# A change to a kernel

A Trainium2 kernel in Tile. Each change is traced through the code before it is run; then its result is given, and at the end why.

## The inputs

From the reference program:

~~~python
kernel_name = 'mk_gnn_preln_d1_gnn_r8_06bf6d'
_drawn_inputs = setup_inputs
def setup_inputs(seed: int=0):
    np.random.seed(seed)
    _w = jnp.asarray
    def _rec_inputs():
        import jax
        import jax.numpy as jnp
        _gk = jax.random.key(seed)
        x = -0.0003713 + 1 * jax.random.normal(jax.random.fold_in(_gk, 1), (12500, 256), jnp.float32)
        _s = jax.random.randint(jax.random.fold_in(_gk, 2), (100000,), 0, 12500, jnp.int32)
        _d = jax.random.randint(jax.random.fold_in(_gk, 3), (100000,), 0, 12500, jnp.int32)
        _loop = jnp.arange(12500, dtype=jnp.int32)
        src = jnp.concatenate([_s, _d, _loop])
        dst = jnp.concatenate([_d, _s, _loop])
        _o = jnp.argsort(dst, stable=True)
        src = src[_o]
        dst = dst[_o]
        edge_type_8 = jax.random.randint(jax.random.fold_in(_gk, 12), (212500,), 0, 8, jnp.int32)
        return (x, src, dst, edge_type_8)
    x, src, dst, edge_type_8 = _rec_inputs()
    def _L0_gnn_setup():
        import jax, jax.numpy as jnp
        import numpy as np
        N_NODES = 6250
        N_EDGES = 100000
        IN_FEAT = 256
        OUT_FEAT = 256
        NUM_RELS = 8
        ALPHA = 0.5
        key = jax.random.key(seed)
        k1, k2, k3, k4, k5, k6 = jax.random.split(key, 6)
        x = jax.random.normal(k1, (N_NODES, IN_FEAT), dtype=jnp.float32)
        edge_index = jax.random.randint(k2, (2, N_EDGES), 0, N_NODES, dtype=jnp.int64)
        edge_type = jax.random.randint(k3, (N_EDGES,), 0, NUM_RELS, dtype=jnp.int64)
        gain = float(np.sqrt(2.0))
        lim_w = gain * float(np.sqrt(6.0 / (IN_FEAT + OUT_FEAT)))
        weight = jax.random.uniform(k4, (NUM_RELS, IN_FEAT, OUT_FEAT), dtype=jnp.float32, minval=-lim_w, maxval=lim_w)
        loop_weight = jax.random.uniform(k5, (IN_FEAT, OUT_FEAT), dtype=jnp.float32, minval=-lim_w, maxval=lim_w)
        h_bias = jnp.zeros((OUT_FEAT,), dtype=jnp.float32)
        return {'edge_index': edge_index, 'x': x, 'edge_type': edge_type, 'weight': weight, 'h_bias': h_bias, 'loop_weight': loop_weight}
    _L0_gnn_all = _L0_gnn_setup()
    _L0_gnn_in = {k: v for k, v in _L0_gnn_all.items() if k in ('weight', 'h_bias', 'loop_weight')}
    del _L0_gnn_all
    return {'x': x, 'src': src, 'dst': dst, 'edge_type_8': edge_type_8, 'L0_gnn_weight': _L0_gnn_in['weight'], 'L0_gnn_h_bias': _L0_gnn_in['h_bias'], 'L0_gnn_loop_weight': _L0_gnn_in['loop_weight']}
def setup_inputs(seed=0):
    import zlib
    import numpy as np
    out = dict(_drawn_inputs(seed))
    spreads = {'L0_gnn_h_bias': (0.0, 0.31)}
    factors = {}
    for name, (base, spread) in spreads.items():
        noise = np.random.default_rng([zlib.crc32(name.encode()), seed]).standard_normal(out[name].shape)
        drawn = base * np.exp(spread * noise) if base else spread * noise
        out[name] = jnp.asarray(drawn.astype(out[name].dtype))
    for name, factor in factors.items():
        out[name] = (out[name] * factor).astype(out[name].dtype)
    return out
~~~

## The kernel

This version passes the check below. Parts that the changes do not touch are left out, as marked.

~~~python
import dataclasses
from contextlib import ExitStack
import concourse.bass as bass
import concourse.tile as tile
from concourse import mybir
from concourse.masks import make_identity, make_lower_triangular
from concourse._compat import with_exitstack
F32 = mybir.dt.float32
BF16 = mybir.dt.bfloat16
I32 = mybir.dt.int32
AF = mybir.ActivationFunctionType
ALU = mybir.AluOpType
AX = mybir.AxisListType
PSUM = bass.MemoryType.PSUM
DRAM = bass.MemoryType.DRAM
SYNC_DEP = mybir.DependencyInfo(mybir.DependencyClass.Sync, mybir.DependencyReason.DATA)
DVE = mybir.EngineType.DVE
P = 128
EPS = 1e-5
ALPHA = 0.5
XG = 4
EDGES = 271
TURN = 16
SPAN = TURN * EDGES
BEFORE = 6
WIDE = 312
SHIFT = 6
LASTS = 22
PLACES = 32
TURNS = 256
NEAR = 8
WIN = 22
REACH = ((0, 13), (0, 22))
GROUP = 128
SLOTS = 6
CLEARED = 3
RING = GROUP * SLOTS
MSGS = 66
AHEAD = 64
QUAD = 4
LEAD = 4
PAIR = 2
LAG = 1
BANKS = 4
DELAY = 6
REST = 3
SOON = 8
BATCH = 4
ROWS = 6
FIRST = 4
LATE = 8
PREP = 232
LOADED = 20
SETTLE = 4
SHARE = 1.15
OVERDUE = 24
REGS = 16
class Plan:
    def __init__(self, N, E):
        U = PAIR * P
        first = P * U
        self.NU = NU = -(-E // U) if E <= first else P + -(-(E - first) // EDGES)
        self.EU = E - (NU - 1) * U if E <= first else E - first - (NU - P - 1) * EDGES
        self.NT = NU * PAIR - (1 if self.EU <= P else 0)
        self.rate = N / E * EDGES
        s = 6.5 * (E / 4) ** 0.5 + EDGES
        lines = [(U, 0), (EDGES, first - P * EDGES)]
        last = (1.05 * EDGES, 1.05 * (first - P * EDGES) - 0.05 * E - 0.8 * EDGES + s)
        self.low = [(a * N / E, (b - s) * N / E) for a, b in [*lines, last]]
        self.high = [(a * N / E, (b + s) * N / E) for a, b in lines]
        self.starts = list(range(0, N, GROUP))
        self.ends = self.starts[1:] + [N]
        self.NG = len(self.starts)
        self.last = [
            min([NU - 1, *(int((e + 2 - b) / a) + 1 for a, b in self.low)]) for e in self.ends]
        self.last[-1] = NU - 1
        self.first = [
            max(0, min(int((s - WIN - 2 - b) / a) for a, b in self.high) - 1) if s else 0
            for s in self.starts]
# ... lines 80 to 84 left out
        self.typed = min([q for q, b in enumerate(self.blocks) if b], default=len(self.blocks))
        assert XG * self.typed >= SLOTS
def general_path(tc, x, src, dst, etype, bias, out, h32, w, wl, ident):
    nc = tc.nc
    N, D = x.shape
    E = src.shape[0]
    KC = D // P
    R = w.shape[2] // D
    with tc.tile_pool(name="gd", bufs=1, space=DRAM) as gd, \
            tc.tile_pool(name="gc", bufs=1) as gc, \
            tc.tile_pool(name="gs", bufs=1) as gs, \
            tc.tile_pool(name="gp", bufs=1, space=PSUM) as gp:
        hx = gd.tile([N * R, D], F32, name="hx")
        acc = gd.tile([N + P, D], F32, name="gacc")
        before = gc.tile([P, P], F32, name="before")
        make_lower_triangular(nc, before, val=1.0, diag=False)
        spare = gc.tile([P, 1], F32, name="spare")
        nc.gpsimd.iota(spare, pattern=[[0, 1]], base=N, channel_multiplier=1,
                       allow_small_or_imprecise_dtypes=True)
        bias_bc = gc.tile([P, D], F32, name="bias_bc")
        nc.sync.dma_start(
            bias_bc, bass.AP(tensor=bias.tensor, offset=bias.offset, ap=[[0, P], [1, D]]))
        def at(a, start, n):
            return a[start : start + n] if isinstance(start, int) else a[bass.ds(start, n)]
        def nodes(d0, n):
            hr = gs.tile([P, D], F32, name="g_hr")
            nc.sync.dma_start(hr[:n], at(h32, d0, n))
            xr = gs.tile([P, D], F32, name="g_xr")
            nc.sync.dma_start(xr[:n], at(x, d0, n))
            pt = gp.tile([P, KC, P], F32, name="g_pt")
            for c in range(KC):
                nc.tensor.transpose(pt[:, c, :n], hr[:n, c * P : (c + 1) * P], ident[:n, :n])
            ht = gs.tile([P, KC, P], F32, name="g_ht")
            nc.vector.tensor_copy(ht[:, :, :n], pt[:, :, :n])
            ph = gp.tile([P, D], F32, name="g_ph")
# ... lines 120 to 124 left out
            hs = gs.tile([P, R, D], F32, name="g_hs")
            for r in range(R):
                pr = gp.tile([P, D], F32, name="g_pr")
# ... lines 128 to 134 left out
        def edges(e0, n):
            column = [[1, n], [1, 1]]
            c = {}
            for name, a in (("s", src), ("d", dst), ("t", etype)):
                i = gs.tile([P, 1], I32, name=f"g_{name}")
                nc.sync.dma_start(i[:n], at(a, e0, n).rearrange("(p q) -> p q", q=1))
                c[name] = gs.tile([P, 1], F32, name=f"g_{name}f")
                nc.vector.tensor_copy(c[name][:n], i[:n])
            row = gs.tile([P, P], I32, name="g_row")
            nc.sync.dma_start(row[:n, :n], at(dst, e0, n).unsqueeze(0).to_broadcast([n, n]))
            same = gs.tile([P, P], F32, name="g_same")
            nc.vector.tensor_copy(same[:n, :n], row[:n, :n])
            nc.vector.tensor_scalar(same[:n, :n], same[:n, :n], c["d"][:n], None, op0=ALU.is_equal)
            earlier = gs.tile([P, P], F32, name="g_earlier")
            nc.vector.tensor_mul(earlier[:n, :n], same[:n, :n], before[:n, :n])
            moved = gs.tile([P, 1], F32, name="g_moved")
            nc.vector.tensor_reduce(moved[:n], earlier[:n, :n], AX.X, ALU.max)
            away = gs.tile([P, 1], F32, name="g_away")
            nc.vector.tensor_sub(away[:n], spare[:n], c["d"][:n])
            nc.vector.tensor_mul(away[:n], away[:n], moved[:n])
            to = gs.tile([P, 1], I32, name="g_to")
            nc.vector.tensor_add(to[:n], away[:n], c["d"][:n])
            of = gs.tile([P, 1], I32, name="g_of")
            nc.vector.scalar_tensor_tensor(
                of[:n], c["s"][:n], float(R), c["t"][:n], op0=ALU.mult, op1=ALU.add)
            m = gs.tile([P, D], F32, name="g_m")
# ... lines 161 to 163 left out
            ps = gp.tile([P, D], F32, name="g_ps")
            nc.tensor.matmul(ps[:n], same[:n, :n], m[:n], start=True, stop=True)
            ss = gs.tile([P, D], F32, name="g_ss")
# ... lines 167 to 189 left out
):
    nc = tc.nc
    N, D = x.shape
    E = src.shape[0]
    R = weight.shape[0]
    KC = D // P
    C = R * max(n for _, n in REACH)
    assert KC * R * WIN <= 512
    plan = Plan(N, E)
    NT = plan.NT
    U = PAIR * P
    NU = plan.NU
    EU = plan.EU
    NB = -(-NU // P)
    TB, SB = (R - 1).bit_length(), SHIFT
# ... lines 205 to 208 left out
    dram = ctx.enter_context(tc.tile_pool(name="dram", bufs=1, space=DRAM))
    h32 = dram.tile([N, D], F32, name="h32")
    const = ctx.enter_context(tc.tile_pool(name="const", bufs=1))
    ident = const.tile([P, P], F32, name="ident")
    eps = const.tile([P, 1], F32, name="eps")
    ones = const.tile([P, 1], F32, name="ones")
    w = const.tile([P, KC, R * D], F32, name="w")
    wl = const.tile([P, KC, D], F32, name="wl")
    low = const.tile([P, NB], F32, name="low")
    high = const.tile([P, NB], F32, name="high")
    counts = const.tile([P, NB], F32, name="counts")
    line = const.tile([P, XG * GROUP], F32, name="line")
    ones_b = const.tile([P, P], BF16, name="ones_b")
    zero = const.tile([P, 1], F32, name="zero")
    steps = const.tile([P, 1], F32, name="steps")
    most = const.tile([P, 1], F32, name="most")
    limit = const.tile([P, 1], F32, name="limit")
    flag = const.tile([1, 1], I32, name="flag")
    NK = -(-N // RING)
    wraps = const.tile([P, NK], F32, name="wraps")
    def place_of(t):
        u, i = divmod(t, PAIR)
        half = 0 if PAIR * u + 1 == NT else PAIR - 1 - i
        return u // P, half, u % P
    with ExitStack() as main:
        ring = main.enter_context(tc.tile_pool(name="ringp", bufs=1))
        acc = ring.tile([P, KC, R, RING + 2 * WIN], F32, name="acc")
        ep = main.enter_context(tc.tile_pool(name="ep", bufs=1))
        rowp = main.enter_context(tc.tile_pool(name="rowp", bufs=ROWS))
        idx = main.enter_context(tc.tile_pool(name="idx", bufs=2))
        cols = main.enter_context(tc.tile_pool(name="cols", bufs=2))
        small = main.enter_context(tc.tile_pool(name="small", bufs=4))
        msgs = main.enter_context(tc.tile_pool(name="msgs", bufs=MSGS // PAIR))
        ohs = main.enter_context(tc.tile_pool(name="ohs", bufs=2 + LEAD // QUAD))
        early = main.enter_context(tc.tile_pool(name="early", bufs=1))
        marks = main.enter_context(tc.tile_pool(name="marks", bufs=1))
        selves = main.enter_context(tc.tile_pool(name="selves", bufs=SLOTS + 1))
        types = main.enter_context(tc.tile_pool(name="types", bufs=2))
        ps_e = main.enter_context(tc.tile_pool(name="ps_e", bufs=1, space=PSUM))
        banks = [ps_e.tile([P, 512], F32, name=f"ps{i}") for i in range(BANKS)]
        ps_c = main.enter_context(tc.tile_pool(name="ps_c", bufs=1, space=PSUM))
        fixed = ps_c.tile([P, 512], F32, name="fixed")
# ... lines 251 to 253 left out
        ps_d = main.enter_context(tc.tile_pool(name="ps_d", bufs=1, space=PSUM))
        pt = ps_d.tile([P, 512], F32, name="pt")
        ps_o = main.enter_context(tc.tile_pool(name="ps_o", bufs=1, space=PSUM))
        outs = [ps_o.tile([P, 2, D], F32, name=f"po{i}") for i in range(2)]
        msg, oh, offsets, kind = {}, {}, {}, {}
        firsts, stops, loops, marked, typed, gidx, col = {}, {}, {}, {}, {}, {}, {}
        added, zeroed = {}, {}
        state = {"h32": None}
        runs = {}
        def in_run(kind, i, last):
            name, count = runs.get(kind, (None, 0))
            key = f"{kind}{count}"
            if last:
                if name is not None:
                    tc.declare_fence(i.ins, group=key)
                runs[kind] = (None, count + 1)
            else:
                tc.no_tile_sem_insts.add(i.ins.name)
                tc.add_to_no_dep_group(key, i.ins)
                runs[kind] = (key, count)
            return i
        def load_indices(b):
            nat = {name: ep.tile([P, WIDE + 1], I32, name=f"nat_{name}") for name in "std"}
# ... lines 277 to 281 left out
            rows_ = min(P, NU - b * P)
            first = P * U + (b - 1) * P * EDGES
            begins = [first + r * EDGES - BEFORE for r in range(rows_)]
            full = sum(e + WIDE + 1 <= E for e in begins)
            spans = [first + k * SPAN for k in range(-(-rows_ // TURN))]
            nat["spans"] = small.tile([P, 2], I32, name="spans")
            if b == NB - 1:
# ... lines 289 to 309 left out
        def turned(got, cols, to):
            def turn():
                for i in range(PAIR):
                    half = slice(i * P, (i + 1) * P)
                    in_run("turns", nc.tensor.transpose(
                        pt[:, half], got[cols][:, half], ident), i == PAIR - 1)
            return [lambda: shared(
                turn, [(2, lambda: nc.vector.tensor_copy(to(), pt[:, :U]))])]
        def work_tile(got, name, tag, dtype=F32):
            got[name] = ep.tile(
                [P, U if tag == 3 else WIDE], dtype, tag=f"work{tag}", name=name)
            return got[name]
        def core(got, name):
            return got[name][:, BEFORE : BEFORE + EDGES]
        def compacted(got, bit, bits, n):
            def step(k):
                m = work_tile(got, "moves", 5, I32)[:, :n]
                nc.vector.tensor_single_scalar(
                    m, packed[:, :n], 1 << (bit + k), op=ALU.bitwise_and)
                nc.vector.copy_predicated(
                    packed[:, : n - (1 << k)], m[:, 1 << k :], packed[:, 1 << k : n])
            return [lambda k=k: step(k) for k in range(bits)]
        def sources(b, got):
            if b == 0:
                def copy():
                    nc.vector.tensor_copy(work_tile(got, "sf", 2)[:, :U], got["s"][:, :U])
                return [copy, *turned(
                    got, "sf", lambda: gidx.setdefault(b, idx.tile([P, U], I32, name="gidx")))]
            def rises():
                nc.vector.tensor_tensor(
                    work_tile(got, "rise", 0), got["d"][:, 1:], got["d"][:, :WIDE], op=ALU.subtract)
            def spans():
                got["from_"] = small.tile([P, 1], F32, name="from_")
                nc.vector.tensor_tensor(got["from_"], got["spans"][:, 0:1], steps, op=ALU.add)
                got["kept"] = small.tile([P, 1], F32, name="kept")
                nc.vector.tensor_tensor(
                    got["kept"], got["spans"][:, 0:1], got["spans"][:, 1:2], op=ALU.subtract)
                nc.vector.tensor_scalar(
                    got["kept"], got["kept"], most, limit if b == NB - 1 else float(U),
                    op0=ALU.add, op1=ALU.min)
            def stays():
                nc.vector.tensor_scalar(
                    work_tile(got, "stay", 1), got["rise"], 0.0, None, op0=ALU.is_equal)
                firsts[b] = small.tile([P, 1], F32, name="firsts")
                nc.vector.tensor_copy(firsts[b], got["d"][:, BEFORE : BEFORE + 1])
            def shifts():
                nc.vector.scalar_tensor_tensor(
                    work_tile(got, "code", 2), got["d"][:, :WIDE], got["from_"], got["stay"],
                    op0=ALU.subtract, op1=ALU.mult)
            def codes():
                nc.vector.scalar_tensor_tensor(
                    got["code"], got["code"], float(R), got["t"][:, :WIDE], op0=ALU.mult, op1=ALU.add)
            def packs():
                nc.vector.scalar_tensor_tensor(
                    packed, got["s"][:, :WIDE], float(1 << (TB + SB)), got["code"],
                    op0=ALU.mult, op1=ALU.add)
            def unpacks():
                nc.vector.tensor_single_scalar(
                    work_tile(got, "from", 5, I32)[:, :U], packed[:, :U], TB + SB,
                    op=ALU.logical_shift_right)
                nc.vector.tensor_scalar(
                    work_tile(got, "sf", 2)[:, :U], got["from"][:, :U], 0.0, float(N - 1),
                    op0=ALU.max, op1=ALU.min)
                nc.vector.tensor_single_scalar(
                    work_tile(got, "rest", 3, I32)[:, :U], packed[:, :U], (1 << (TB + SB)) - 1,
                    op=ALU.bitwise_and)
            return [rises, spans, stays, shifts, codes, packs, *compacted(got, TB, SB, WIDE), unpacks,
                    *turned(got, "sf", lambda: gidx.setdefault(b, idx.tile([P, U], I32, name="gidx")))]
        def last_edges(b, got):
            if b == 0:
                return []
            def selves_():
                nc.vector.tensor_tensor(
                    work_tile(got, "same", 5)[:, :EDGES], core(got, "s"), core(got, "d"),
                    op=ALU.is_equal)
            def ends():
                nc.vector.scalar_tensor_tensor(
                    work_tile(got, "end", 2)[:, :EDGES], core(got, "rise"), 1.0, got["same"][:, :EDGES],
                    op0=ALU.is_equal, op1=ALU.mult)
            def moves():
                nc.vector.scalar_tensor_tensor(
                    core(got, "rise"), core(got, "d"), firsts[b], line[:, :EDGES],
                    op0=ALU.subtract, op1=ALU.subtract)
            def codes():
                nc.vector.scalar_tensor_tensor(
                    core(got, "rise"), core(got, "rise"), -2.0 * R, core(got, "t"),
                    op0=ALU.mult, op1=ALU.add)
            def packs():
                nc.vector.scalar_tensor_tensor(
                    packed[:, :EDGES], core(got, "rise"), 1.0, got["end"][:, :EDGES],
                    op0=ALU.add, op1=ALU.mult)
            def number():
                got["ends"] = small.tile([P, 1], F32, name="number")
                nc.vector.tensor_reduce(got["ends"], got["end"][:, :EDGES], AX.X, ALU.add)
                stops[b] = small.tile([P, 1], F32, name="ends")
                nc.vector.tensor_tensor(stops[b], firsts[b], got["ends"], op=ALU.add)
            def kept():
                nc.vector.tensor_single_scalar(
                    work_tile(got, "kinds", 5, I32)[:, :LASTS], packed[:, :LASTS], 2 * R - 1,
                    op=ALU.bitwise_and)
                loops[b] = small.tile([P, 2, PLACES + LASTS], BF16, name="loops")
                nc.vector.memset(loops[b][:, 0, LASTS:PLACES], 0.0)
                nc.vector.scalar_tensor_tensor(
                    loops[b][:, 0, :LASTS], line[:, :LASTS], got["ends"], got["kinds"][:, :LASTS],
                    op0=ALU.is_lt, op1=ALU.mult)
            def begins():
                at = small.tile([P, LASTS], I32, name="at")
                nc.vector.tensor_scalar(at, line[:, :LASTS], firsts[b], None, op0=ALU.add)
                nc.vector.tensor_single_scalar(at, at, TURNS - 1, op=ALU.bitwise_and)
                nc.vector.tensor_copy(loops[b][:, 0, PLACES:], at)
                nc.vector.tensor_scalar(
                    loops[b][:, 1, :], loops[b][:, 0, :], -1.0, None, op0=ALU.mult)
            return [selves_, ends, moves, codes, packs, number,
                    *compacted(got, TB + 1, (EDGES - 1).bit_length(), EDGES), kept, begins]
        def columns(b, got):
            halves = [(slice(i * P, (i + 1) * P), o, n)
                      for i, (o, n) in enumerate(REACH if b < NB - 1 else ((0, WIN), (0, WIN)))]
            def bases():
                if b == 0:
                    got["first"] = got["d"][:, 0:1]
                else:
                    up = small.tile([P, 1], I32, name="up")
                    nc.vector.tensor_single_scalar(
                        up, got["rest"][:, 0:1], TB, op=ALU.logical_shift_right)
                    got["first"] = small.tile([P, 1], F32, name="first")
                    nc.vector.tensor_tensor(got["first"], up, got["from_"], op=ALU.add)
                got["base"] = small.tile([P, 1], F32, name="base")
# ... lines 437 to 439 left out
            def plain():
                nc.vector.tensor_scalar(
                    work_tile(got, "col", 2)[:, :U], got["d"][:, :U], got["base"], None,
                    op0=ALU.subtract)
            def plain_from():
                work_tile(got, "there", 1)
                for h, o, _ in halves:
                    nc.vector.tensor_scalar(
                        got["there"][:, h], got["col"][:, h], float(o), None, op0=ALU.is_ge)
            def plain_to():
                for h, o, n in halves:
                    nc.vector.scalar_tensor_tensor(
                        got["there"][:, h], got["col"][:, h], float(o + n), got["there"][:, h],
                        op0=ALU.is_lt, op1=ALU.mult)
            def plain_typed():
                nc.vector.scalar_tensor_tensor(
                    got["col"][:, :U], got["col"][:, :U], float(R), got["t"][:, :U],
                    op0=ALU.mult, op1=ALU.add)
            def plain_final():
                for h, o, _ in halves:
                    nc.vector.scalar_tensor_tensor(
                        got["col"][:, h], got["col"][:, h], float(1 - R * o), got["there"][:, h],
                        op0=ALU.add, op1=ALU.mult)
            def plain_sum():
                nc.vector.tensor_reduce(
                    counts[:, b : b + 1], got["there"][:, :U], AX.X, ALU.add)
            def offs():
                off = small.tile([P, 1], F32, name="off")
                nc.vector.tensor_tensor(off, got["from_"], got["base"], op=ALU.subtract)
                got["add"] = small.tile([P, PAIR], F32, name="add")
                for i, (_, o, _) in enumerate(halves):
                    nc.vector.tensor_scalar(
                        got["add"][:, i : i + 1], off, float(R), float(1 - R * o),
                        op0=ALU.mult, op1=ALU.add)
            def fits():
                fit = got["fit"] = small.tile([P, 1], F32, name="fit")
# ... lines 476 to 478 left out
                far = small.tile([P, 4], F32, name="far")
                nc.vector.tensor_tensor(far[:, 0:1], got["first"], got["base"], op=ALU.subtract)
# ... lines 481 to 490 left out
            def there():
                nc.vector.tensor_scalar(
                    work_tile(got, "there", 1)[:, :U], line[:, :U], got["kept"], None, op0=ALU.is_lt)
            def moved():
                work_tile(got, "col", 2)
                for i, (h, _, _) in enumerate(halves):
                    nc.vector.tensor_scalar(
                        got["col"][:, h], got["rest"][:, h], got["add"][:, i : i + 1], 0.0,
                        op0=ALU.add, op1=ALU.max)
            def to():
                for h, _, n in halves:
                    nc.vector.scalar_tensor_tensor(
                        got["there"][:, h], got["col"][:, h], float(n * R), got["there"][:, h],
                        op0=ALU.is_le, op1=ALU.mult)
            def final():
                nc.vector.tensor_tensor(
                    got["col"][:, :U], got["col"][:, :U], got["there"][:, :U], op=ALU.mult)
            def valid():
                nc.vector.tensor_scalar(
                    got["there"][:, :U], got["col"][:, :U], 0.0, None, op0=ALU.is_gt)
            def sum_():
                got["valid"] = small.tile([P, 1], F32, name="valid")
                nc.vector.tensor_reduce(got["valid"], got["there"][:, :U], AX.X, ALU.add)
            def all_():
                nc.vector.scalar_tensor_tensor(
                    got["valid"], got["ends"], float(LASTS), got["valid"], op0=ALU.min, op1=ALU.add)
                nc.vector.tensor_tensor(
                    counts[:, b : b + 1], got["valid"], got["fit"], op=ALU.mult)
            if b == 0:
                return [
                    bases, plain, plain_from, plain_to, plain_typed, plain_final, plain_sum, *turned(
                        got, "col", lambda: col.setdefault(b, cols.tile([P, U], F32, name="cols")))]
            return [bases, offs, fits, there, moved, to, final, valid, sum_, all_,
                    *turned(got, "col", lambda: col.setdefault(b, cols.tile([P, U], F32, name="cols")))]
        def places(b, got):
            def wraps_():
                got["wrapped"] = small.tile([P, NK], F32, name="wrapped")
                nc.vector.tensor_scalar(
                    got["wrapped"], wraps, got["base"][:, 0:1], None, op0=ALU.is_lt)
            def turns():
                got["turns"] = small.tile([P, 1], F32, name="turns")
                nc.vector.tensor_reduce(got["turns"], got["wrapped"], AX.X, ALU.add)
            def position():
                got["pos"] = small.tile([P, 1], F32, name="pos")
                nc.vector.scalar_tensor_tensor(
                    got["pos"], got["turns"], float(-RING), got["base"][:, 0:1],
                    op0=ALU.mult, op1=ALU.add)
            def turn():
                nc.tensor.transpose(pt[0:1, :P], got["pos"], ident)
            def keep():
                place[b] = small.tile([1, P], I32, name="offs")
                nc.vector.tensor_copy(place[b], pt[0:1, :P])
            return [wraps_, turns, position, lambda: shared(turn, [(2, keep)], wait=SETTLE)]
        def verdict(got):
            def count():
                got["count"] = small.tile([P, 1], F32, name="count")
                nc.vector.tensor_reduce(got["count"], counts, AX.X, ALU.add)
            def total():
                nc.tensor.matmul(pt[0:1, 0:1], got["count"], ones, start=True, stop=True)
            def differs():
                nc.vector.tensor_scalar(flag, pt[0:1, 0:1], float(E), None, op0=ALU.not_equal)
            def compare():
                shared(total, [(2, differs)], wait=SETTLE)
            def load():
                state["general"] = nc.values_load(flag[0:1, 0:1], min_val=0, max_val=1)
            return [count, compare, load]
        place = {}
        jobs, active, writes, background = [], [], [], []
        done = {"norm": 0, "weights": False, "late": [], "tile": None, "free": 0, "step": False}
        def shared(first, then, ready=lambda: True, wait=0):
            if done["tile"] is None:
                first()
                for _, f in then:
                    f()
                return
            jobs.append((first, list(then), ready, done["tile"] + wait, done["step"]))
        def advance(t):
            if active:
                at, f, _ = active[0]
                if t is None and writes:
                    writes.pop(0)[2]()
                elif (t is None or at <= t) and not writes:
                    active.pop(0)
                    f()
                    if not active:
                        done["free"] = done["tile"] + 2
                return
            for k, (first, then, ready, at, of_step) in enumerate(jobs):
                if ready() and (t is None or max(at, done["free"]) <= t):
                    jobs.pop(k)
                    first()
                    active.extend((done["tile"] + d, f, of_step) for d, f in then)
                    return
        def step():
            while held():
                advance(None)
            done["step"] = True
            background.pop(0)[1]()
            done["step"] = False
        def held():
            return any(j[-1] for j in active) or any(j[-1] for j in jobs)
        def prepare(b):
            got = {}
            return [
                lambda: got.update(load_indices(b)), *sources(b, got), *last_edges(b, got),
                *columns(b, got), *places(b, got), *(verdict(got) if b == NB - 1 else [])]
        pieces = []
        for d in range(0, N, XG * P):
# ... lines 599 to 602 left out
        def rows_of(a, i):
            d, k, n = pieces[i]
            return a[d : d + k * n].rearrange("(k p) d -> p k d", p=n)
        bunch = []
        def moments(rows_, n, then):
            if not bunch:
                bunch.append(small.tile([P, 2 * BATCH, 6], F32, name="stats"))
                if n < P:
                    nc.vector.memset(bunch[0], 0.0)
            stats = bunch[0]
            for row in rows_:
                k = sum(len(r) for r, _, _ in bunch[1:])
                in_run("stats", nc.vector.bn_stats(stats[:n, k, :], row), row is rows_[-1])
                bunch.append(([row], n, None))
            bunch.append(([], n, then))
        def close():
            if not bunch:
                return []
            stats, parts = bunch[0], bunch[1:]
# ... lines 622 to 625 left out
            both = small.tile([P, 2 * BATCH, 3], F32, name="both")
            nc.vector.tensor_tensor(both[:, :k, :], halves[:, :, 0, :], halves[:, :, 1, :], op=ALU.add)
            spread = small.tile([P, 2 * BATCH], F32, name="spread")
# ... lines 629 to 633 left out
            rstd = small.tile([P, 2 * BATCH], F32, name="rstd")
            nc.scalar.activation(rstd[:, :k], spread[:, :k], AF.Sqrt, bias=eps, scale=1.0 / D)
            shift = small.tile([P, 2 * BATCH], F32, name="shift")
            def after():
                nc.vector.reciprocal(rstd[:, :k], rstd[:, :k])
                nc.vector.scalar_tensor_tensor(
                    shift[:, :k], both[:, :k, 1], -0.5, rstd[:, :k], op0=ALU.mult, op1=ALU.mult)
                for j, (row, n) in enumerate(rows_):
                    nc.scalar.activation(
                        row, row, AF.Relu, bias=shift[:n, j : j + 1], scale=rstd[:n, j : j + 1])
                for _, _, then in parts:
                    if then is not None:
                        then()
            return [after]
        xts = {}
        def load_rows(i):
            if i < len(pieces):
                _, k, n = pieces[i]
                xts[i] = rowp.tile([P, XG, D], F32, tag="rows", name="xt")
                nc.sync.dma_start(xts[i][:n, :k, :], rows_of(x, i))
        def norm_rows(i):
            d, k, n = pieces[i]
            xt = xts.pop(i)
            def rest():
                nc.sync.dma_start(rows_of(h32, i), xt[:n, :k, :])
                load_rows(i + ROWS - 2)
            moments([xt[:n, j, :] for j in range(k)], n, rest)
        def gather(t):
            if t % PAIR == 0:
                both = msgs.tile([P, PAIR, D], F32, name="msg")
# ... lines 664 to 667 left out
            else:
                kind[t] = "h" if state["h32"] is not None and t >= state["h32"] + LATE else "x"
            table = {"h": h32, "x": x}[kind[t]]
            b, i, u = place_of(t)
# ... lines 672 to 675 left out
        def onehots(t):
            n = min(QUAD, NT - t)
            o = ohs.tile([P, QUAD // PAIR, PAIR, C], F32, tag="oh", name="oh")
# ... lines 679 to 688 left out
            for i in range(n):
                oh[t + i] = o[:, i // PAIR, place_of(t + i)[1], :]
                made[t + i] = j.ins.name
        def load_offsets(u0):
            n = min(REGS, NU - u0)
            b, q = divmod(u0, P)
            _, vals = nc.values_load_multi_w_load_instructions(
                place[b][0:1, q : q + n], engines=[DVE], min_val=0, max_val=RING - 1,
                skip_runtime_bounds_check_because="clamped to the ring where it is computed")
            for i, v in enumerate(vals):
                offsets[u0 + i] = v
        def edge_sums(t):
            m, o = msg.pop(t), oh.pop(t)
            if t % PAIR == 0:
                bank = banks[t // PAIR % BANKS]
# ... lines 704 to 706 left out
            width = R * (REACH[0][1] if i and t // (PAIR * P) < NB - 1 else WIN)
            end = t == NT - 1 or i == PAIR - 1
            free = added.get(t // PAIR - BANKS)
            if i == 0 and free is not None and latest["pe"] is not None:
                tc.add_manual_dep(latest["pe"], free.name, SYNC_DEP, reason="bank is free")
            if i == 0 and latest["pe"] is not None:
                tc.add_manual_dep(latest["pe"], made[t], SYNC_DEP, reason="one-hots are made")
            for c in range(KC):
# ... lines 715 to 717 left out
                in_run("sums", j, end and c == KC - 1)
            latest["pe"] = j.ins
            return ps
        sums = {}
        latest, made = {"pe": None}, {}
        order = RING + WIN
        def add_sums(u, ps):
            a = acc[:, :, :, bass.ds(offsets.pop(u), WIN)]
            a = dataclasses.replace(a, dep_tracking_offset=order)
            ps = ps.rearrange("p c (d r) -> p c r d", r=R)
            i = nc.vector.tensor_tensor(a, a, ps, op=ALU.add)
            added[u] = i.ins
            for g in range(1, plan.NG):
                if plan.first[g] == u:
                    while plan.first[g] and (g, "slot") not in zeroed:
                        advance(None)
                    assert not plan.first[g] or (g, "slot") in zeroed
                    for k in [k for k in zeroed if k[0] == g or k[1] == "wrap"]:
                        tc.add_manual_dep(
                            i.ins, zeroed.pop(k).name, SYNC_DEP, reason="columns are empty")
        def clear(g):
            s0 = g % SLOTS * GROUP
            a = acc[:, :, :, s0 : s0 + GROUP].rearrange("p c r d -> p (c r) d")
            i = nc.scalar.activation(a, zero.unsqueeze(2).to_broadcast([P, KC * R, GROUP]), AF.Copy)
            zeroed[g, "slot"] = i.ins
        def turn_nodes(g, pool, written=None):
            n = plan.ends[g] - plan.starts[g]
            pst = pt[:, : KC * P].rearrange("p (c d) -> p c d", c=KC)
            def turn():
                rows_ = got["h", g // XG][:, g % XG, :]
                for c in range(KC):
                    in_run("turns", nc.tensor.transpose(
                        pst[:, c, :n], rows_[:n, c * P : (c + 1) * P], ident[:n, :n]), c == KC - 1)
            def keep():
                got["self", g] = pool.tile([P, KC, GROUP], F32, name="self_t")
                i = nc.scalar.activation(got["self", g][:, :, :n], pst[:, :, :n], AF.Copy)
                if written:
                    tc.add_manual_dep(
                        i.ins, written[0].name, SYNC_DEP, reason="one reader at a time")
            return turn, keep, pst
        def begin(g):
            n = plan.ends[g] - plan.starts[g]
            q, k = divmod(g, XG)
            written = []
            turn, keep, pst = turn_nodes(g, selves, written)
            s0 = g % SLOTS * GROUP
            def own(r):
                of = typed[q][:, k * GROUP : k * GROUP + n].unsqueeze(1).to_broadcast([P, KC, n])
                i = nc.vector.scalar_tensor_tensor(
                    acc[:, :, r, s0 : s0 + n], of, float(r + 1), pst[:, :, :n],
                    op0=ALU.is_equal, op1=ALU.mult)
                in_run("own", i, r == R - 1)
                if r == R - 1:
                    zeroed[g, "slot"] = i.ins
                    written.append(i.ins)
            def write():
                for r in range(R):
                    writes.append((g, 0.42, lambda r=r: own(r)))
            shared(turn, [(2, write), (2, keep)], lambda: q in typed)
        def mark(q):
            while any(b not in loops for b in plan.blocks[q]):
                step()
            marked[q] = []
            for k, b in enumerate(plan.blocks[q]):
                m = marks.tile([P, 2, XG * GROUP], BF16, tag=f"mark{k}", name="mark")
                for i, edge in enumerate((firsts[b], stops[b])):
                    in_run("marks", nc.vector.tensor_scalar(
                        m[:, i, :], line, edge, float(-plan.starts[XG * q]),
                        op0=ALU.subtract, op1=ALU.is_ge), b == plan.blocks[q][-1] and i == 1)
                marked[q].append((b, m))
        def find_types(q):
            def find():
                parts = [(b, m, i) for b, m in marked.pop(q) for i in range(2)]
                for b, m, i in parts:
                    in_run("types", nc.tensor.matmul(
                        pt[: PLACES + LASTS], loops[b][:, i, :], m[:, i, :],
                        start=(b, m, i) == parts[0], stop=(b, m, i) == parts[-1]),
                        (b, m, i) == parts[-1])
            def kinds_of():
                of = marks.tile([P, 2, XG * GROUP], BF16, tag="mark0", name="of")
                nc.vector.tensor_tensor(
                    of[:LASTS, 0, :].rearrange("p (h n) -> p h n", n=TURNS),
                    pt[PLACES : PLACES + LASTS, :].rearrange("p (h n) -> p h n", n=TURNS),
                    line[PLACES : PLACES + LASTS, :TURNS].unsqueeze(1).to_broadcast(
                        [LASTS, XG * GROUP // TURNS, TURNS]), op=ALU.is_equal)
                nc.vector.tensor_tensor(
                    of[:LASTS, 1, :], of[:LASTS, 0, :], pt[:LASTS, :], op=ALU.mult)
                marked[q] = of[:LASTS, 1, :]
            shared(find, [(2, kinds_of)])
            def spread():
                nc.tensor.matmul(pt, ones_b[:LASTS], marked.pop(q), start=True, stop=True)
            def types_of():
                typed[q] = types.tile([P, XG * GROUP], BF16, name="types")
                nc.scalar.activation(typed[q], pt, AF.Copy)
            shared(spread, [(1, types_of)], lambda: q in marked, wait=SETTLE)
        got = {}
        def load_groups(name, table, q):
            if XG * q >= plan.NG:
                return
            d0, d1 = plan.starts[XG * q], plan.ends[min(plan.NG, XG * (q + 1)) - 1]
            full, rest = divmod(d1 - d0, P)
            rows_ = got[name, q] = rowp.tile([P, XG, D], F32, tag="rows", name=f"{name}r")
            if full:
                nc.sync.dma_start(
                    rows_[:, :full, :],
                    table[d0 : d0 + full * P].rearrange("(k p) d -> p k d", p=P))
            if rest:
                nc.sync.dma_start(rows_[:rest, full, :], table[d0 + full * P : d1])
        def group_ahead(g):
            q, k = divmod(g, XG)
            def load(q):
                load_groups("x", x, q)
                if q < plan.typed:
                    load_groups("h", h32, q)
# ... lines 832 to 835 left out
                def turned_nodes():
                    turn, keep, _ = turn_nodes(g, early)
                    shared(turn, [(1, keep)])
# ... lines 839 to 842 left out
        def wrap(g):
            i = nc.vector.tensor_add(
                acc[:, :, :, 0:WIN], acc[:, :, :, 0:WIN], acc[:, :, :, RING : RING + WIN])
            tc.add_manual_dep(i.ins, added[plan.last[g]].name, SYNC_DEP, reason="sums complete")
            nc.vector.memset(acc[:, :, :, RING : RING + WIN], 0.0)
        def group_work(g):
# ... lines 849 to 851 left out
            def product(r, c):
# ... lines 853 to 864 left out
                if (r, c) == (R, 0) and g < 2:
                    tc.add_manual_dep(i.ins, done["bias"], SYNC_DEP, reason="one engine at a time")
                if r < R and first_dep[0]:
                    first_dep[0] = False
                    tc.add_manual_dep(i.ins, added[plan.last[g]].name, SYNC_DEP, reason="sums complete")
# ... lines 870 to 894 left out
            def last():
                done["late"].append((done["tile"] + REST, finish))
# ... lines 897 to 902 left out
        with tc.manual_schedule():
# ... lines 904 to 908 left out
            iota_i = marks.tile([P, XG * GROUP], I32, tag="mark0", name="iota_i")
            nc.gpsimd.iota(iota_i, pattern=[[1, XG * GROUP]], base=0, channel_multiplier=0)
            tid = small.tile([P, NB], I32, name="tid")
# ... lines 912 to 923 left out
            for bound, lines in ((low, plan.low), (high, plan.high)):
                whole = small.tile([P, NB], I32, name="whole")
                f = small.tile([P, NB], F32, name="bound_f")
                nc.vector.tensor_scalar(f, tid, *lines[0], op0=ALU.mult, op1=ALU.add)
                for a, b in lines[1:]:
                    other = small.tile([P, NB], F32, name="bound_o")
# ... lines 930 to 934 left out
            turn = small.tile([P, 1], I32, name="turn")
# ... lines 936 to 952 left out
            def load_weights():
                bias_in = got["bias"] = rowp.tile([P, XG, D], F32, tag="rows", name="biasr")[:, 0, :]
                nc.sync.dma_start(
                    bias_in, bass.AP(tensor=bias.tensor, offset=bias.offset, ap=[[0, P], [1, D]]))
                for c in range(KC):
                    nc.sync.dma_start(
                        w[:, c, :].rearrange("p (r o) -> p r o", r=R),
                        weight[:, c * P : (c + 1) * P, :].rearrange("r p o -> p r o"))
                    nc.sync.dma_start(wl[:, c, :], loop_weight[c * P : (c + 1) * P, :])
            def scale_weights():
                for o in outs:
                    i = nc.vector.tensor_copy(o[:, 1, :], got["bias"])
                done["bias"] = i.ins.name
                for c in range(KC):
                    nc.scalar.mul(w[:, c, :], w[:, c, :], scale)
                    nc.scalar.mul(wl[:, c, :], wl[:, c, :], loop_scale)
                done["weights"] = True
            def norms_end(t):
                state["h32"] = t + AHEAD
                load_weights()
                background.append((t + 6, scale_weights))
                background.sort(key=lambda a: a[0])
            def blocks_ahead(t):
                for b in range(1, NB):
                    if t == max(0, U * b - PREP):
                        for k, f in enumerate(prepare(b)):
                            background.append((t + (LOADED + k if k else 0), f))
                        background.sort(key=lambda a: a[0])
            def batch(t):
                ts = [t + i for i in range(BATCH) if kind.get(t + i) == "x"]
                if ts:
                    moments([msg[i] for i in ts], P, None)
                return close()
# ... lines 986 to 1006 left out
            for t in range(NT):
# ... lines 1008 to 1038 left out
                ps = edge_sums(t)
                while late and late[0][0] <= t:
                    late.pop(0)[1]()
                    credit -= 0.83
                advance(t)
                while writes and credit > 0:
                    _, cost, f = writes.pop(0)
                    credit -= cost
                    f()
                if active:
                    advance(t)
                if not active:
                    advance(t)
                while (background and background[0][0] <= t and not held()
                       and (credit > 0 or background[0][0] <= t - OVERDUE)):
                    step()
                    credit -= 0.65
                budget = total = 0.0
                for _, until, c, _ in queue:
                    total += c
                    budget = max(budget, total / max(1, until - t) + 1e-9)
                while queue and (budget > 0 and t >= queue[0][0] or t >= queue[0][1]):
                    _, _, c, f = queue.pop(0)
                    budget -= c
                    f()
                if t % PAIR == PAIR - 1 or t == NT - 1:
                    waiting.append((t // PAIR, ps))
                while waiting and (len(waiting) > LAG or t == NT - 1):
                    u, ps = waiting.pop(0)
                    add_sums(u, ps)
                    while (next_group < plan.NG and plan.last[next_group] <= u
                           and (done["weights"] or (NT <= 400 and done["norm"] == len(pieces)))):
                        g = next_group
                        while background and NT <= 400:
                            step()
                        until = PAIR * (plan.first[g + SLOTS] - 3) - REST if g + SLOTS < plan.NG else NT - 1
                        ready = t + max(0, min(DELAY, NT - 1 - t - 2 * DELAY))
                        if g >= plan.NG - SOON:
                            ready = min(ready, t + 1)
                        until = max(ready, min(until, ready + int(GROUP / plan.rate * PAIR)))
                        if g >= plan.NG - SOON:
                            until = min(until, ready + DELAY)
                        if g and g % SLOTS == 0:
                            wrap(g)
                        work = [] if g else group_ahead(0)
                        work += group_work(g)
                        if g + 1 < plan.NG:
                            work[-8:-8] = group_ahead(g + 1)
                        for c, f in work:
                            queue.append((ready, until, c, f))
                        next_group += 1
            while background:
                step()
            while queue or late:
                if late:
                    late.pop(0)[1]()
                else:
                    queue.pop(0)[3]()
    with tc.If(state["general"]):
        general_path(tc, x, src, dst, etype, bias, out, h32, w, wl, ident)
_INS = ['x', 'src', 'dst', 'edge_type_8', 'L0_gnn_weight', 'L0_gnn_h_bias', 'L0_gnn_loop_weight']
def kernel(**inputs):
# ... lines 1101 to 1107 left out
    for name in _INS:
        a = _np.ascontiguousarray(inputs[name])
        arrays[f"in_{name}_dram"] = a
        args.append(nc.dram_tensor(f"in_{name}_dram", a.shape, _mybir.dt.from_np(a.dtype), kind="ExternalInput").ap())
    shape = tuple(inputs["x"].shape)
    args.append(nc.dram_tensor("out_0_dram", shape, _mybir.dt.float32, kind="ExternalOutput").ap())
# ... lines 1114 to 1118 left out
~~~

## The check

Each version is built for the chip and then run in the instruction-level simulator with its race detector on. The run must end, and the outputs must be finite and agree with the reference within bounds. A version can fail by a data race, a semaphore race, a deadlock, NaN or inf, wrong values, a read of memory that it has not written, or a refusal by the build. The simulator fills memory that was never written with NaN and refuses most reads of bytes that still belong to an earlier tile. Tile gives a tile its slot at its first write; tiles of one tag take their slots in the order in which the code first writes them, while other ready work may be reordered; a deadlock over slots is found when the kernel is built.

## Change 1, to the kernel above

~~~diff
--- before.py
+++ after.py
@@ -52,6 +52,7 @@
 PREP = 232
 LOADED = 20
 SETTLE = 4
+ROOM = 5
 SHARE = 1.15
 OVERDUE = 24
 REGS = 16
@@ -314,7 +315,7 @@
                     in_run("turns", nc.tensor.transpose(
                         pt[:, half], got[cols][:, half], ident), i == PAIR - 1)
             return [lambda: shared(
-                turn, [(2, lambda: nc.vector.tensor_copy(to(), pt[:, :U]))])]
+                turn, [(2, lambda: nc.vector.tensor_copy(to(), pt[:, :U]))], wait=SETTLE)]
         def work_tile(got, name, tag, dtype=F32):
             got[name] = ep.tile(
                 [P, U if tag == 3 else WIDE], dtype, tag=f"work{tag}", name=name)
@@ -551,9 +552,7 @@
                 nc.vector.tensor_scalar(flag, pt[0:1, 0:1], float(E), None, op0=ALU.not_equal)
             def compare():
                 shared(total, [(2, differs)], wait=SETTLE)
-            def load():
-                state["general"] = nc.values_load(flag[0:1, 0:1], min_val=0, max_val=1)
-            return [count, compare, load]
+            return [count, compare]
         place = {}
         jobs, active, writes, background = [], [], [], []
         done = {"norm": 0, "weights": False, "late": [], "tile": None, "free": 0, "step": False}
@@ -573,7 +572,7 @@
                     active.pop(0)
                     f()
                     if not active:
-                        done["free"] = done["tile"] + 2
+                        done["free"] = done["tile"] + ROOM
                 return
             for k, (first, then, ready, at, of_step) in enumerate(jobs):
                 if ready() and (t is None or max(at, done["free"]) <= t):
@@ -722,19 +721,19 @@
         latest, made = {"pe": None}, {}
         order = RING + WIN
         def add_sums(u, ps):
+            empty = []
+            for g in range(1, plan.NG):
+                if plan.first[g] == u:
+                    while plan.first[g] and (g, "slot") not in zeroed:
+                        advance(None)
+                    empty += [zeroed.pop(k) for k in [k for k in zeroed if k[0] == g]]
             a = acc[:, :, :, bass.ds(offsets.pop(u), WIN)]
             a = dataclasses.replace(a, dep_tracking_offset=order)
             ps = ps.rearrange("p c (d r) -> p c r d", r=R)
             i = nc.vector.tensor_tensor(a, a, ps, op=ALU.add)
             added[u] = i.ins
-            for g in range(1, plan.NG):
-                if plan.first[g] == u:
-                    while plan.first[g] and (g, "slot") not in zeroed:
-                        advance(None)
-                    assert not plan.first[g] or (g, "slot") in zeroed
-                    for k in [k for k in zeroed if k[0] == g or k[1] == "wrap"]:
-                        tc.add_manual_dep(
-                            i.ins, zeroed.pop(k).name, SYNC_DEP, reason="columns are empty")
+            for j in empty:
+                tc.add_manual_dep(i.ins, j.name, SYNC_DEP, reason="columns are empty")
         def clear(g):
             s0 = g % SLOTS * GROUP
             a = acc[:, :, :, s0 : s0 + GROUP].rearrange("p c r d -> p (c r) d")
@@ -1089,6 +1088,9 @@
                         next_group += 1
             while background:
                 step()
+            while held():
+                advance(None)
+            state["general"] = nc.values_load(flag[0:1, 0:1], min_val=0, max_val=1)
             while queue or late:
                 if late:
                     late.pop(0)[1]()
~~~

### Trace

1. The hunks, in the diff's order.
 - `ROOM = 5` is a new constant.
 - `turned` gets `wait=SETTLE` on its `pt` transposes.
 - `verdict` drops `load`; `count` and `compare` remain.
 - `done["free"]` moves from tile+2 to tile+ROOM, which spaces all users of the `pt` bank.
 - `add_sums` waits for `zeroed` before it builds the add on `acc`. It collects the instructions in `empty` and attaches the deps afterwards. The assert and the `"wrap"` clause go.
 - After the tile loop, `while held(): advance(None)` and then the `values_load` of `flag`.

2. Sizes. N=12500 and E=212500, so `first` = 128*256 = 32768. NU = 128 + ceil(179732/271) = 128 + 664 = 792. EU = 179732 - 663*271 = 59, which is at most 128, so NT = 1583 and NB = 7. `plan.rate` = 15.94 nodes a unit, so a group of 128 spans about 8 units or 16 tiles, and four groups span 64 tiles.

3. `turned` with a wait. Could a later background step overwrite the transposes' source before they are emitted? `sf`, `code`, `end` and `col` share tag `work2` in `ep` with bufs=1. A shared job made inside `step` carries `of_step` True. The tile loop steps only under `not held()`. `step` itself begins with `while held(): advance(None)`, and `advance(None)` ignores both `at` and `done["free"]`. So the `sf` transposes and the copy into `gidx` are emitted before `selves_` and `ends` run. `mark` also reaches background work only through `step`. The wait cannot reorder users of `work2`.

4. Block 0. Where `done["tile"]` is None, `shared` returns before reading `wait`, so no `None + 4` is formed. The jobs list is not used there.

5. Does a block still finish in time? For b=1 preparation starts at tile 256-232 = 24 and its steps begin at 44. `sources` has 6 + 6 + 1 + 1 = 14 steps, so `gidx` is asked for near tile 58. A gather 64 tiles ahead wants it near 192. The whole list is about 47 steps, ending near tile 91 plus queueing. Three step-made jobs at 25 tiles each would still end near 170, and the places come into use near 224. For b=6 the start is 1304 and the verdict follows near 1375 to 1450, far below 1583. The consuming lines in gather and onehots are left out, but the margin is large.

6. `ROOM`. A begin job runs thus: `turn` at t, `write` at t+2, eight `own` writes by credit, then `keep`; the next job may start 5 tiles after that rather than 2. Per 64 tiles there are four begins (7 each plus write time w), find (7), spread (6) and about 0.75 block jobs (5): 46 + 4w, against 26 + 4w before. With w near 3 this is 58, under 64 but closer. What if the jobs fall behind? A late begin reaches `add_sums` with `(g, "slot")` absent, which is the next step.

7. The forced path. Old order: the add is emitted, then `advance(None)` may emit `own` on the same Vector queue, and the add depends on it. With the order as written, which `tc.manual_schedule()` keeps, and strict FIFO on VectorE, as the Trainium skill's PSUM page states, that add would wait on an instruction behind it. New order: `while plan.first[g] and (g, "slot") not in zeroed: advance(None)` runs first, then `i = nc.vector.tensor_tensor(a, a, ps, op=ALU.add)`. Every `own` lies ahead of the add, so the longer spacing cannot form that cycle.

8. Can the forced loop spin for ever? With None, `advance` empties `writes`, then `active`, then takes the first ready job. Begin needs `q in typed`, which `types_of` sets after `spread`, which needs `q in marked`. A pending chain therefore drains in order. It spins only if begin or find was never queued, or if the slot is one that `clear` fills and `clear` has not run. The calls of begin and find sit in the partly left-out group_work. Their queue limit is at most `PAIR * (plan.first[g + SLOTS] - 3) - REST`, that is 2*first-9, while `add_sums(first)` comes near 2*first+3. Neither number depends on ROOM.

9. Are the deps still complete? `empty += [zeroed.pop(k) ...]` takes keys with `k[0] == g`, and each is attached with `SYNC_DEP` after the add exists. That matters because `dep_tracking_offset=order` points tracking at columns 790 onward, so slot ordering rests on these manual deps. The lost clause is `k[1] == "wrap"`. The printed writers of `zeroed` are `clear` and `own`, both with `"slot"`; `wrap` is printed whole and stores nothing. No edge is lost among the printed lines. `offsets.pop(u)` still happens once, and `added[u]` is set before its later readers; nothing that `advance` calls in the printed code reads it.

10. Shared `pt` reads. `keep` on ScalarE takes its dep on `written[0]`. In `advance`, `keep` can pop only with `writes` empty, so `own(7)` has already appended. The two engines stay apart on the bank, in the forced path too.

11. Tag `mark0`, bufs=1: could a delayed `spread(q)` be emitted after `mark(q+1)` rewrites the slot? The forced begin of a group in q pulls find and spread first. By the plan's bounds its slack is roughly 30 tiles, while one `mark` comes about 64 tiles after the last. The exact call points are left out; the estimate leaves room. `types` (2) and `selves` (7) are allocated later than before, not earlier.

12. The flag. `differs` writes `flag` in a step-made job. After the loop, `while background: step()` leaves at most that job, and `while held(): advance(None)` emits it before `nc.values_load(flag[0:1, 0:1], ...)`. `flag` is in `const`, so it stays live. `state["general"]` is set before `tc.If`, and the printed code reads it nowhere earlier. Remaining `queue` and `late` work follows on the engines without needing the load.

13. Weighing. The riskiest place is the rearranged wait for `zeroed` under heavier job spacing. It is closed by running `advance(None)` before the add is emitted and attaching `empty` after. What remains possible is a slot or job-timing stall in left-out call points (D). The forecast is a pass.

Verdict before the run: it passes the check (chance of passing: 84 in 100).

### Result

The version passed the check. It also gave the right result on a Trainium2 chip.

## Why change 1 passed

A near version deadlocked:

~~~text
DeadlockException: Deadlock detected!
Tile msg_5203 (needed by I-5206, InstDMACopy from kernel.py::672) is waiting for a slot of tag 'msg' (without tag= or offset=, a tile's tag is its name) of pool 'msgs' (bufs=33); all of that tag's slots are held by msg_4458, msg_4476, msg_4498, msg_4518, msg_4542, msg_4559, msg_4577, msg_4632, msg_4656, msg_4674, msg_4697, msg_4715, msg_4733, msg_4753, msg_4771, msg_4787, msg_4807, msg_4826, msg_4846, msg_4871, msg_4893, msg_4913, msg_4935, msg_4988, msg_5016, msg_5039, msg_5074, msg_5095, msg_5113, msg_5131, msg_5155, msg_5171, msg_5189.
[cut]
~~~

From that version to this one:

~~~diff
--- before.py
+++ after.py
@@ -722,4 +722,10 @@
         order = RING + WIN
         def add_sums(u, ps):
+            empty = []
+            for g in range(1, plan.NG):
+                if plan.first[g] == u:
+                    while plan.first[g] and (g, "slot") not in zeroed:
+                        advance(None)
+                    empty += [zeroed.pop(k) for k in [k for k in zeroed if k[0] == g]]
             a = acc[:, :, :, bass.ds(offsets.pop(u), WIN)]
             a = dataclasses.replace(a, dep_tracking_offset=order)
@@ -727,12 +733,6 @@
             i = nc.vector.tensor_tensor(a, a, ps, op=ALU.add)
             added[u] = i.ins
-            for g in range(1, plan.NG):
-                if plan.first[g] == u:
-                    while plan.first[g] and (g, "slot") not in zeroed:
-                        advance(None)
-                    assert not plan.first[g] or (g, "slot") in zeroed
-                    for k in [k for k in zeroed if k[0] == g or k[1] == "wrap"]:
-                        tc.add_manual_dep(
-                            i.ins, zeroed.pop(k).name, SYNC_DEP, reason="columns are empty")
+            for j in empty:
+                tc.add_manual_dep(i.ins, j.name, SYNC_DEP, reason="columns are empty")
         def clear(g):
             s0 = g % SLOTS * GROUP
~~~

The fragile place is the forced path in `add_sums`. When a group's first unit arrives before its slot has been written, `advance(None)` emits the remaining jobs on the spot, and among them `own`, which runs on VectorE.

In the near version `nc.vector.tensor_tensor(a, a, ps, op=ALU.add)` was emitted first, and `advance(None)` could then put `own` behind it. `tc.add_manual_dep(i.ins, zeroed.pop(k).name, ...)` made the add wait for that later instruction. `tc.manual_schedule()` keeps the written order on VectorE, and VectorE's queue is strict FIFO (a skill page), so the add holds the engine and waits for work behind it.

The message shows the far end: all 33 slots of `msg` are held and a gather needs another. The likely chain, whose links the message does not print, is that the stuck add keeps its bank, `edge_sums` makes a later matmul wait through `added.get(t // PAIR - BANKS)`, and the messages are never consumed.

In the passing version the loop over `plan.first[g] == u` stands before the add, so every forced `own` precedes it, and `empty` keeps the instructions until `i` exists. The kernel before the change had the old order too; there the shorter spacing, `done["tile"] + 2`, likely let each begin finish before its first unit, so the loop had nothing to emit.

The trace in hindsight. The forecast was right. Step 7 decided it: it names the add waiting on an `own` behind it in a FIFO queue and the new order that removes this, which is the near version's fault. Nothing that the forecast rests on is false; step 5's 44 is one too low, since the first step after the load is queued at `t + LOADED + 1`, tile 45, which changes nothing in its margin.

The load sum in step 6, "58, under 64 but closer", is an estimate; the near version's deadlock makes it likely that some begin is forced late at ROOM = 5. Steps 8 and 11 rested on call points in left-out parts of `group_work`. The pass settles their doubts about an endless forced loop and about `mark0` for the simulator's run, and step 9's dropped `"wrap"` clause likewise.

To carry over. When jobs on a shared bank are spaced further apart, check each place that forces a late job out: under `tc.manual_schedule()`, an instruction that is to wait for the forced work must be emitted after it if both sit on one strict FIFO engine.
